# A change to a kernel

A Trainium2 kernel in raw Bass. Each change is traced through the code before it is run; then its result is given, and at the end why.

## The inputs

From the reference program:

~~~python
kernel_name = 'mk_gnn_resnorm_d1_gnn_r8_8d9e11'
_drawn_inputs = setup_inputs
def setup_inputs(seed: int=0):
    np.random.seed(seed)
    _w = jnp.asarray
    def _rec_inputs():
        import jax
        import jax.numpy as jnp
        _gk = jax.random.key(seed)
        x = -0.000202 + 1 * jax.random.normal(jax.random.fold_in(_gk, 1), (6250, 256), jnp.float32)
        src = jax.random.randint(jax.random.fold_in(_gk, 2), (200000,), 0, 6250, jnp.int32)
        dst = jax.random.randint(jax.random.fold_in(_gk, 3), (200000,), 0, 6250, jnp.int32)
        _o = jnp.argsort(dst, stable=True)
        src = src[_o]
        dst = dst[_o]
        return (x, src, dst)
    x, src, dst = _rec_inputs()
    def _L0_gnn_setup():
        import jax, jax.numpy as jnp
        import numpy as np
        N_NODES = 3125
        N_EDGES = 50000
        D = 256
        key = jax.random.key(seed)
        k1, k2, k3, k4, k5 = jax.random.split(key, 5)
        feat = jax.random.normal(k1, (N_NODES, D), dtype=jnp.float32)
        src = jax.random.randint(k2, (N_EDGES,), 0, N_NODES, dtype=jnp.int32)
        dst = jax.random.randint(k3, (N_EDGES,), 0, N_NODES, dtype=jnp.int32)
        a = float(np.sqrt(6.0 / (D + D)))
        W1 = jax.random.uniform(k4, (D, D), minval=-a, maxval=a, dtype=jnp.float32)
        W2 = jax.random.uniform(k5, (D, D), minval=-a, maxval=a, dtype=jnp.float32)
        b = jnp.zeros((D,), dtype=jnp.float32)
        return {'feat': feat, 'W1': W1, 'W2': W2, 'b': b, 'src': src, 'dst': dst}
    _L0_gnn_all = _L0_gnn_setup()
    _L0_gnn_in = {k: v for k, v in _L0_gnn_all.items() if k in ('W1', 'W2', 'b')}
    del _L0_gnn_all
    return {'x': x, 'src': src, 'dst': dst, 'L0_gnn_W1': _L0_gnn_in['W1'], 'L0_gnn_W2': _L0_gnn_in['W2'], 'L0_gnn_b': _L0_gnn_in['b']}
def setup_inputs(seed=0):
    import zlib
    import numpy as np
    out = dict(_drawn_inputs(seed))
    spreads = {'L0_gnn_b': (0.0, 0.8)}
    factors = {'L0_gnn_W2': 5.306}
    for name, (base, spread) in spreads.items():
        noise = np.random.default_rng([zlib.crc32(name.encode()), seed]).standard_normal(out[name].shape)
        drawn = base * np.exp(spread * noise) if base else spread * noise
        out[name] = jnp.asarray(drawn.astype(out[name].dtype))
    for name, factor in factors.items():
        out[name] = (out[name] * factor).astype(out[name].dtype)
    return out
~~~

## The kernel

This version passes the check below. Parts that the changes do not touch are left out, as marked.

~~~python
from contextlib import ExitStack
import concourse.bass as bass
from concourse import mybir
F32 = mybir.dt.float32
BF16 = mybir.dt.bfloat16
I32 = mybir.dt.int32
U16 = mybir.dt.uint16
F16 = mybir.dt.float16
ALU = mybir.AluOpType
ACT = mybir.ActivationFunctionType
AX_X = mybir.AxisListType.X
P = 128
TILES = 8
RING = 4
QUARTERS = 4
W = 48
NEAR = 4
LAG = 2
LEAD = 2
GATHER_BLOCKS = 23
LIST_N = 4
LIST_T = 2
LISTS_W = 2
KEY_RING = 4
EROW = 64
PAD_ID = 8191
PARTS = 3
X_CHUNKS = 7
HT = 16
UNROLL = 20
FIRST_TURNS = 2
HI_RING = 4
STEP_LEAD = 8
SIGN_GROUPS = (4, 9, 14, 19)
HIGH_ON_ACT = (1, 3, 4, 6)
LOW_ON_DVE = ()
SPAN = 7
BATCH = 4
SLOTS = 8
def build(nc, x, src, dst, w1, w2, bias, out):
    N, D = x.shape
    E = src.shape[0]
    H = D // P
    BLOCKS = -(-N // P)
    BG = GATHER_BLOCKS
    BD = BLOCKS - BG
    ROWS_LAST = N - (BLOCKS - 1) * P
    HIST_GROUPS = -(-E // (P * HT * UNROLL)) * UNROLL
    GROUPS = BG * QUARTERS + 1
    TC = -(-HIST_GROUPS * HT // P)
    TT = TC * P
    GT = -(-(GROUPS + 1) // QUARTERS) * QUARTERS * TILES
    FULL_CHUNKS = E // (P * P)
    REST_ROWS, REST_EDGES = divmod(E - FULL_CHUNKS * P * P, P)
    BC = BLOCKS // X_CHUNKS
    WN = LISTS_W * LIST_N
    WT = LISTS_W * LIST_T
    WB = P // WN
    WQ = WB // QUARTERS
    SETS = -(-BD * WB * LISTS_W // P)
    WE = LIST_T * P
    WROWS = WE // EROW
    ND0 = BG * P
    LKEYS = LIST_N * BLOCKS
    KEYS = LISTS_W * LKEYS
    TAB = SETS * P * LIST_T
    assert TAB >= (BD * WB + 2 * WQ) * WT and SETS * LIST_N < P and E % EROW == 0
    ROW_CHUNKS = TC * P // EROW
    SET_N = P * LIST_N
    assert SET_N & (SET_N - 1) == 0
    TAKEN = GROUPS * TILES + SETS * WE + GROUPS
    y_dram = nc.dram_tensor("y_parts", [BLOCKS * P, PARTS * D], BF16, kind="Internal").ap()
    ctx = ExitStack()
    with ctx:
        def sb(name, shape, dt):
            return ctx.enter_context(nc.sbuf_tensor(name, shape, dt))
        def sem(name):
            return ctx.enter_context(nc.semaphore(name))
# ... lines 79 to 110 left out
        with ph1:
            def sb1(name, shape, dt):
                return ph1.enter_context(nc.sbuf_tensor(name, shape, dt))
# ... lines 114 to 141 left out
            WWORDS = 2 * SETS * WE
# ... lines 143 to 145 left out
            free = words[:, 3 * WWORDS:].bitcast(F32)
            in_group = free[:, 0:GROUPS * TILES]
            in_window = free[:, GROUPS * TILES:GROUPS * TILES + SETS * WE]
            half_lo = words[:, -TT:].bitcast(F32)
            lo_step = words[:, -TT - HT * P:-TT].bitcast(BF16).rearrange("p (k t n) -> p k t n", k=2, t=HT)
            taken = free[:, GROUPS * TILES + SETS * WE:].bitcast(BF16)[:, 0:TAKEN]
            in_reach = words[0:1, -TT - HT * P - 3 * P:].bitcast(F32)[:, 0:GROUPS]
            assert GROUPS <= P and 3 * WWORDS + GROUPS * TILES + SETS * WE + TAKEN // 2 + 1 <= (
                BLOCKS * (PARTS * D + 2) // 2 - TT - HT * P - 3 * P)
            differ = words[:, -TT - HT * P - P:-TT - HT * P].bitcast(F32)
# ... lines 156 to 164 left out
            def ps1(name, shape):
                return ph1.enter_context(nc.psum_tensor(name, shape, F32))
# ... lines 167 to 172 left out
            total_ps = base_ps
            batches = [(s, c, min(4, TC - c)) for s in (1, 0) for c in range(0, TC, 4)]
            DST_BATCHES = len(batches) // 2
            assert UNROLL % HI_RING == 0 and (UNROLL - len(SIGN_GROUPS)) % 2 == 0 and len(SIGN_GROUPS) % 2 == 0
            assert SIGN_GROUPS[0] >= STEP_LEAD - HI_RING and all(b >= a + STEP_LEAD for a, b in
                                                                 zip(SIGN_GROUPS, SIGN_GROUPS[2:] + tuple(q + UNROLL for q in SIGN_GROUPS)))
            with nc.Block() as block:
                @block.sync
                def _(sp):
# ... lines 182 to 201 left out
                    for c in range(X_CHUNKS):
                        if c + 1 in LOW_ON_DVE:
                            sp.wait_ge(s_lo_dve, sum(i <= c + 1 for i in LOW_ON_DVE))
                        else:
                            sp.wait_ge(s_lo3, sum(i + 1 not in LOW_ON_DVE for i in range(c + 1)))
                        sp.dma_start(y_dram[c * BC * P:(c + 1) * BC * P, :].rearrange("(c p) d -> p c d", p=P),
                                     yp_1[:, c * BC:(c + 1) * BC, 0:PARTS * D]
# ... lines 209 to 211 left out
                def _(pool):
# ... lines 213 to 221 left out
                    nc.gpsimd.iota(thr_i[:, :], pattern=[[SET_N, SETS]], base=ND0, channel_multiplier=LIST_N)
                    nc.gpsimd.iota(held_i[0:1, :], pattern=[[P, GT // TILES // QUARTERS], [0, QUARTERS]], base=-LAG * P,
                                   channel_multiplier=0)
                    nc.gpsimd.iota(iota_i[:, :], pattern=[[1, LKEYS]], base=0, channel_multiplier=0)
# ... lines 226 to 245 left out
                    GE = GROUPS * TILES
                    m = [0]
                    def link(ins):
                        m[0] += 1
                        ins.then_inc(s_mask, 1)
                        pool.wait_ge(s_mask, m[0])
                    def within(mask, values, low, high):
                        link(nc.gpsimd.tensor_scalar(mask, values, low, high, ALU.max, ALU.min))
                        link(nc.gpsimd.tensor_tensor(mask, mask, values, ALU.subtract))
                        link(nc.gpsimd.tensor_scalar(mask, mask, 0.0, None, ALU.is_equal))
                    pool.wait_ge(s_near1, 1)
                    within(in_reach[:, :], near[0:1, 0:GROUPS], float(P), float(NEAR * P))
                    pool.wait_ge(s_rel, 1)
                    within(in_group[:, :], rel[:, 0:GE], 0.0, float(W - 1))
# ... lines 260 to 267 left out
                    for c in range(X_CHUNKS):
                        if c + 1 not in LOW_ON_DVE:
                            pool.wait_ge(s_mid, c + 1)
                            b = slice(c * BC, (c + 1) * BC)
# ... lines 272 to 274 left out
                def _(dve):
                    n = [0]
                    def link(ins):
                        n[0] += 1
                        ins.then_inc(s_setup, 1)
                        dve.wait_ge(s_setup, n[0])
# ... lines 281 to 301 left out
                    SHARE = ROW_CHUNKS // 2
# ... lines 303 to 319 left out
                    def factor_hots(j, q):
                        g = j * UNROLL + q
                        for k, n, hots in ((1, BLOCKS, hi_hot1), (0, P, lo_hot1)):
                            if k == 0 and q in SIGN_GROUPS:
                                continue
                            dve.wait_ge(s_hist, g + (1 if k == 1 else HI_RING - 1))
                            half = q % HI_RING if k == 1 else sum(i not in SIGN_GROUPS for i in range(q)) % 2
                            last = nc.vector.tensor_tensor(hots[:, half, :, :], iota_x[:, 0:n, :],
                                                           lohi[:, k, bass.ds(g * HT, HT)].unsqueeze(1)
                                                           .to_broadcast([P, n, HT]), ALU.is_equal)
                        last.then_inc(s_hot1, 1)
                    with nc.vector.Fori(0, FIRST_TURNS) as j:
                        for q in range(UNROLL):
                            factor_hots(j, q)
                    nc.vector.tensor_scalar(idx_tab[:, :], srcT[:, 0:GT], float(N - 1), None, ALU.min)
                    dve.wait_ge(s_basep, 1)
                    link(nc.vector.tensor_tensor(near[0:1, :], base_ps[0:1, 0:GT // TILES], held[0:1, :], ALU.subtract))
                    nc.vector.sem_inc(s_near1, 1)
                    nc.vector.tensor_scalar(base_i[0:1, :], near[0:1, :], 0.0, float(NEAR * P), ALU.max, ALU.min)
                    nc.vector.tensor_tensor(rel[:, :].rearrange("p (g t) -> p g t", t=TILES),
                                            dstT[:, 0:GT].rearrange("p (g t) -> p g t", t=TILES),
# ... lines 341 to 345 left out
                    for s in range(SETS):
                        last = nc.vector.tensor_scalar(wkey[:, 0, s, :], wedge[:, 1, s, :], thr[:, s:s + 1],
                                                       float(LIST_N), ALU.subtract, ALU.min)
                    link(last)
                    link(nc.vector.tensor_scalar(wkey[:, 0, :, :], wkey[:, 0, :, :], -1.0, float(BLOCKS),
# ... lines 351 to 358 left out
                    link(nc.vector.reduce_sum(total[0:1, :], total_ps[0:1, :], axis=AX_X))
                    nc.vector.tensor_scalar(general[0:1, :], total[0:1, :], float(E + GROUPS), None,
                                            ALU.not_equal).then_inc(s_flag, 1)
                    dve.wait_ge(s_histall, 1)
# ... lines 363 to 371 left out
                    for c in range(X_CHUNKS):
                        if c not in HIGH_ON_ACT:
                            for b in range(c * BC, (c + 1) * BC):
                                last = nc.vector.tensor_scalar(yp[:, b, 0, :], xs[:, b, :], rs[:, b:b + 1], None,
                                                               ALU.mult)
                            last.then_inc(s_hi, 1)
                            dve.wait_ge(s_hi, sum(i not in HIGH_ON_ACT for i in range(c + 1)))
                        else:
                            dve.wait_ge(s_hi_act, sum(i in HIGH_ON_ACT for i in range(c + 1)))
                        for b in range(c * BC, (c + 1) * BC):
# ... lines 382 to 405 left out
                    def steps(j):
                        for at, q in enumerate(SIGN_GROUPS):
                            g = j * UNROLL + q
                            act.wait_ge(s_hist, g - (STEP_LEAD - HI_RING - 1))
                            for t in range(HT):
                                last = nc.scalar.activation(lo_step[:, at % 2, t, :], iota_b[:, :], ACT.Sign,
                                                            bias=half_lo[:, bass.ds(g * HT + t, 1)])
                            last.then_inc(s_step, 1)
# ... lines 414 to 441 left out
                def _(pe):
                    pe.wait_ge(s_const, 1)
                    for b, (k, c, m) in enumerate(batches):
                        pe.wait_ge(s_edgef if k else s_edgef_src, 1)
                        if b >= 2:
                            pe.wait_ge(s_trc, b - 1)
# ... lines 448 to 465 left out
                    def histogram(j, q):
                        g = j * UNROLL + q
                        pe.wait_ge(s_hot1, g + 1)
                        if q in SIGN_GROUPS:
                            at = SIGN_GROUPS.index(q)
                            pe.wait_ge(s_step, j * len(SIGN_GROUPS) + (at + 1))
                        half = sum(i not in SIGN_GROUPS for i in range(q)) % 2
                        for t in range(HT):
                            if q in SIGN_GROUPS:
                                last = nc.tensor.matmul(step_ps[:, 0:BLOCKS], lo_step[:, at % 2, t, :],
                                                        hi_hot1[:, q % HI_RING, :, t], start=False, stop=False)
                            else:
                                last = nc.tensor.matmul(hist_ps[:, 0:BLOCKS], lo_hot1[:, half, :, t],
                                                        hi_hot1[:, q % HI_RING, :, t], start=False, stop=False)
# ... lines 480 to 500 left out
                    for at in range(0, TAKEN, 512):
                        n = min(512, TAKEN - at)
                        last = nc.tensor.matmul(total_ps[0:1, 0:n], ones_b[:, :], taken[:, at:at + n],
                                                start=(at == 0), stop=(at + n == TAKEN))
# ... lines 505 to 510 left out
        with ph2:
            def sb2(name, shape, dt):
                return ph2.enter_context(nc.sbuf_tensor(name, shape, dt))
            def ps2(name, shape, dt=F32):
                return ph2.enter_context(nc.psum_tensor(name, shape, dt))
# ... lines 516 to 551 left out
            s_grp = sem("s_grp")
            s_acc = sem("s_acc")
            s_spread = sem("s_spread")
            s_lo = sem("s_lo")
# ... lines 556 to 559 left out
            s_gb = sem("s_gb")
            s_near = sem("s_near")
            s_g0 = sem("s_g0")
            def pair(name):
                return [sem(f"{name}0"), sem(f"{name}1")]
# ... lines 565 to 568 left out
            CW = H * W
            STEPS = max(BG, BD - LEAD) + LAG
            LOOP = (LAG + 1, min(BG, BD - LEAD))
            SPLIT = [0] + [BLOCKS * i // (WB - 1) for i in range(WB)]
            def parts_of(j):
                if not isinstance(j, int):
                    return (QUARTERS, True, True, True, True)
                c = j + LEAD
                return (max(0, min(QUARTERS, GROUPS - j * QUARTERS)) if j >= 0 else 0, c < BD, 1 <= c <= BD,
                        LAG <= j < BG + LAG, LAG <= c < BD + LAG)
            def run(engine, step):
                for j in range(-LEAD, LOOP[0]):
                    step(j)
                with engine.Fori(*LOOP) as j:
                    step(j)
                for j in range(LOOP[1], STEPS):
                    step(j)
            def landed(j, q):
                return (j * (QUARTERS // RING) + (q // RING + 1)) * (16 * TILES)
            def turn(j, k):
                n = j - LAG + 1 - LEAD if k == 1 else j - LAG + 2 + LEAD
                return max(1, min(n, (BD, BG)[k] + 1)) if isinstance(j, int) else n
            def block_of(j, k):
                return j - LAG + k * BG
            with nc.Block() as block:
                @block.sync
                def _(sp):
                    def load(j, k):
                        b = block_of(j, k)
                        n = ROWS_LAST if isinstance(b, int) and b == BLOCKS - 1 else P
                        sp.dma_start(xb[0:n, k, :], x[bass.ds(b * P, n), :]).then_inc(s_xb[k], 16)
                    def finish(j, k, more):
                        b = block_of(j, k)
                        n = ROWS_LAST if isinstance(b, int) and b == BLOCKS - 1 else P
                        sp.wait_ge(s_o[k], j - LAG + 1)
                        sp.dma_start(out[bass.ds(b * P, n), :], o_sb[0:n, :]).then_inc(s_out[k], 16)
                        if more:
                            load(j + 1, k)
                        sp.wait_ge(s_out[k], (j - LAG) * 16 + 16)
                        sp.sem_inc(s_stored[k], 1)
                    def step(j):
                        for k in (1, 0):
                            if parts_of(j)[3 + k]:
                                finish(j + k * LEAD, k, not isinstance(j, int) or parts_of(j + 1)[3 + k])
                    def steps():
                        load(LAG, 1)
                        load(LAG, 0)
                        for k in range(2):
                            sp.sem_inc(s_stored[k], 1)
                        for j in range(LAG - LEAD, LAG):
                            step(j)
                        with nc.sync.Fori(LAG, LOOP[1]) as j:
                            step(j)
                        for j in range(LOOP[1], STEPS):
                            step(j)
                    steps()
                @block.gpsimd
                def _(pool):
                    def gathers(j, q):
                        pool.wait_ge(s_idx, j * QUARTERS + (q + 1))
                        nc.gpsimd.nop(nofuse=True)
                        pool.wait_ge(s_grp, j * QUARTERS + (q + 1))
                        nc.gpsimd.nop(nofuse=True)
                        for t in range(TILES):
                            nc.gpsimd.indirect_dma_start(
                                out=y_rows[:, q % RING, t, :], out_offset=None, in_=y_dram[:, :],
                                in_offset=bass.IndirectOffsetOnAxis(ap=idx8[:, q % RING, t:t + 1], axis=0)
                            ).then_inc(s_rows[q % RING], 16)
# ... lines 637 to 642 left out
                    nc.gpsimd.nop(nofuse=True)
                    with nc.gpsimd.Fori(0, GROUPS // QUARTERS) as j:
                        for q in range(QUARTERS):
                            gathers(j, q)
                    for g in range(GROUPS // QUARTERS * QUARTERS, GROUPS):
                        gathers(g // QUARTERS, g % QUARTERS)
                @block.scalar
                def _(act):
                    def copy_idx(j, q):
                        nc.scalar.copy(idx8[:, q % RING, :], idx_tab[:, bass.ds((j * QUARTERS + q) * TILES, TILES)]
                                       ).then_inc(s_idx, 1)
                    def spread(Q):
                        act.wait_ge(s_lo, Q + 1)
                        nc.scalar.copy(spread_lo[:, :, :],
                                       lo_tab[:, bass.ds(Q * (WQ * WT), WQ * WT)].unsqueeze(2)
                                       .to_broadcast([P, WQ * WT, P])).then_inc(s_spread, 1)
                    def keep_counts(j, i):
                        act.wait_ge(s_win, j * WB + (i + 3))
                        if i == 0:
                            act.wait_ge(s_dense, j + 1)
                        at = counts[:, bass.ds(j % 2, 1), :, i * WN:(i + 1) * WN].rearrange("p o s d -> p (o s) d")
                        nc.scalar.copy(at, win_ps[:, i % 2, 0:KEYS].rearrange("p (d s) -> p s d", s=BLOCKS)
                                       ).then_inc(s_cnt, 1)
                    def block_sums(j):
                        act.wait_ge(s_near, j)
                        act.wait_ge(s_g0, j - LAG + 1)
                        nc.scalar.copy(gb[:, :, :], gT[:, bass.ds((j % 2) * H, H), 0:P]).then_inc(s_gb, 1)
                        nc.scalar.copy(cb[0:1, :], cnt[0:1, bass.ds(j % 2, 1), 0:P].rearrange("p o n -> p (o n)")
                                       ).then_inc(s_gb, 1)
                    def copy_uvT(j, k):
                        act.wait_ge(s_uvT[k], j - LAG + 2)
                        act.wait_ge(s_prod[1 - k], turn(j, k))
                        nc.scalar.copy(uvT[:, :, :], uvT_ps[:, :].rearrange("p (h n) -> p h n", n=P)
                                       ).then_inc(s_uvc[k], 1)
                    def row_norm(j, k):
                        act.wait_ge(s_emb[k], j - LAG + 2)
                        nc.scalar.activation(ysum[:, k, :], emb[:, k, :], ACT.Square, accum_out=ss[:, k:k + 1]
                                             ).then_inc(s_sq[k], 1)
                        act.wait_ge(s_sq[k], j - LAG + 1)
                        nc.scalar.activation(nrm[:, k:k + 1], ss[:, k:k + 1], ACT.Sqrt).then_inc(s_norm[k], 1)
                    def row_std(j, k):
                        act.wait_ge(s_var[k], j - LAG + 1)
                        nc.scalar.activation(std[:, k:k + 1], veps[:, k:k + 1], ACT.Sqrt).then_inc(s_std[k], 1)
                    def step(j):
                        groups, windows, _, end0, end1 = parts_of(j)
                        c = j + LEAD
                        more = not isinstance(j, int) or c + 1 < BD
                        for q in range(QUARTERS):
                            for i in range(WQ):
                                if (q, i) == (2, 0) and end1:
# ... lines 693 to 705 left out
                                if (q, i) == (1, 2) and end0:
                                    copy_uvT(j, 0)
                                if i == 1 and windows and (q < QUARTERS - 1 or more):
                                    spread(c * QUARTERS + (q + 2))
                            if not isinstance(j, int) or 0 <= j and j * QUARTERS + q + RING < GROUPS:
                                act.wait_ge(s_rows[q % RING], landed(j, q))
                                copy_idx(j, q + RING)
# ... lines 713 to 718 left out
                def _(pe):
                    def group(j, q):
                        g = j * QUARTERS + q
                        pe.wait_ge(s_rows[q % RING], landed(j, q))
                        pe.wait_ge(s_hot, g + 1)
                        pe.wait_ge(s_acc, g + 1)
                        for h in range(H):
                            for t in range(TILES):
                                for m in range(PARTS):
                                    at = m * D + h * P
                                    nc.tensor.matmul(grp_ps[:, q % 2, h * W:(h + 1) * W], y_rows[:, q % RING, t, at:at + P],
                                                     hot[:, q % 2, t, :], start=(t == 0 and m == 0),
                                                     stop=(t == TILES - 1 and m == PARTS - 1))
                        for t in range(TILES):
                            last = nc.tensor.matmul(grp_ps[0:1, q % 2, CW:CW + W], ones_b[:, :], hot[:, q % 2, t, :],
                                                    start=(t == 0), stop=(t == TILES - 1))
                        last.then_inc(s_grp, 1)
                    def window(j, i):
                        if i % WQ == 0:
                            pe.wait_ge(s_lo, j * QUARTERS + (i // WQ + 2))
                        pe.wait_ge(s_key, j * WB + (i + 1))
                        pe.wait_ge(s_cnt, j * WB + (i + 1))
                        for t in range(WT):
                            at = t // LIST_T * LKEYS
                            last = nc.tensor.matmul(win_ps[:, i % 2, at:at + LKEYS],
                                                    lo_hot[:, (i // WQ) % 2, (i % WQ) * WT + t, :],
                                                    key_hot[:, i % KEY_RING, t, :],
                                                    start=(t % LIST_T == 0), stop=(t % LIST_T == LIST_T - 1))
                        last.then_inc(s_win, 1)
                    def product(j, i):
                        if i == 1:
                            if isinstance(j, int) and j == 1:
                                pe.wait_ge(s_zero, 1)
                            pe.wait_ge(s_cnt, j * WB + 2)
                            pe.wait_ge(s_uv[1], j)
                        for s in range(SPLIT[i], SPLIT[i + 1]):
                            lhsT = counts[:, bass.ds((j + 1) % 2, 1), s, :].rearrange("p o d -> p (o d)")
                            for m in range(PARTS) if s > 0 else reversed(range(PARTS)):
                                n = D + 1 if m == PARTS - 1 else D
                                last = nc.tensor.matmul(g_ps[:, 1, 0:n], lhsT, yp_1[:, s, m * D:m * D + n],
                                                        start=(s == 0 and m == PARTS - 1),
                                                        stop=(s == BLOCKS - 1 and m == PARTS - 1))
                        if i == WB - 1:
                            last.then_inc(s_dense, 1)
                    def turn_sums(j):
                        pe.wait_ge(s_gb, 2 * (j - LAG) + 2)
                        pe.wait_ge(s_uv[0], j - LAG + 1)
                        for h in range(H):
                            nc.tensor.transpose(g_ps[:, 0, h * P:(h + 1) * P], gb[:, h, :], ident[:, :])
                        nc.tensor.matmul(g_ps[:, 0, D:D + 1], cb[0:1, :], ones_b[0:1, 0:1],
                                         start=True, stop=True).then_inc(s_g0, 1)
                    def turn_uv(j, k):
                        pe.wait_ge(s_uv[k], j - LAG + 2)
                        pe.wait_ge(s_uvc[1 - k], turn(j, k))
                        for i in range(2):
                            for h in range(H):
                                last = nc.tensor.transpose(uvT_ps[:, (i * H + h) * P:(i * H + h + 1) * P],
                                                           uv[:, i, h * P:(h + 1) * P], ident[:, :])
                        last.then_inc(s_uvT[k], 1)
                    def weights(j, k):
                        pe.wait_ge(s_uvc[k], j - LAG + 2)
                        pe.wait_ge(s_emb[1 - k], turn(j, k))
                        for i, w in enumerate((w1_sb, w2_sb)):
                            for h in range(H):
                                last = nc.tensor.matmul(emb_ps[:, 0:D], uvT[:, i * H + h, :], w[:, h, :],
                                                        start=(i == 0 and h == 0), stop=(i == 1 and h == H - 1))
                        last.then_inc(s_prod[k], 1)
                    def step(j):
                        groups, windows, products, end0, end1 = parts_of(j)
                        c = j + LEAD
                        for q in range(QUARTERS):
                            if q < groups:
                                group(j, q)
                            for i in range(q * WQ, (q + 1) * WQ):
                                if windows:
                                    window(c, i)
                                if products:
                                    product(c, i)
                                if i == WQ - 1 and end0:
                                    turn_sums(j)
                                if i == 2 and end1:
                                    turn_uv(c, 1)
                                if i == WQ and end1:
                                    weights(c, 1)
                                if i == WQ + 1 and end0:
                                    turn_uv(j, 0)
                                if i == 2 * WQ - 1 and end0:
                                    weights(j, 0)
                    nc.tensor.sem_inc(s_grp, RING)
                    nc.tensor.sem_inc(s_win, 2)
                    nc.tensor.sem_inc(s_dense, 2)
                    nc.tensor.sem_inc(s_g0, 1)
                    for k in range(2):
                        nc.tensor.sem_inc(s_uvT[k], 1)
                        nc.tensor.sem_inc(s_prod[k], 1)
                    run(nc.tensor, step)
                @block.vector
                def _(dve):
                    def one_hots(j, q):
                        g = j * QUARTERS + q
                        dve.wait_ge(s_grp, g + (RING - 1))
                        nc.vector.tensor_tensor(hot[:, q % 2, :, :],
                                                iota_f[:, 0:W].unsqueeze(1).to_broadcast([P, TILES, W]),
                                                rel[:, bass.ds(g * TILES, TILES)].unsqueeze(2).to_broadcast([P, TILES, W]),
                                                ALU.is_equal).then_inc(s_hot, 1)
                    def accumulate(j, g, half):
                        if isinstance(g, int) and g == 0:
                            dve.wait_ge(s_zero, 1)
                        base = nc.vector.value_load(base_i[0:1, bass.ds(g, 1)], min_val=0, max_val=NEAR * P)
                        dve.wait_ge(s_grp, g + (RING + 1))
                        at = gT[:, bass.ds((j % 2) * H, H), bass.ds(base, W)]
                        nc.vector.tensor_tensor(at, at, grp_ps[:, half, 0:CW].rearrange("p (h w) -> p h w", h=H), ALU.add)
                        at = cnt[0:1, bass.ds(j % 2, 1), bass.ds(base, W)].rearrange("p o w -> p (o w)")
                        nc.vector.tensor_tensor(at, at, grp_ps[0:1, half, CW:CW + W], ALU.add).then_inc(s_acc, 1)
                        dve.wait_ge(s_acc, g + 3)
                    def move_on(j):
                        if not isinstance(j, int) or j > LAG:
                            dve.wait_ge(s_gb, 2 * (j - LAG))
                        keep = (NEAR - 1) * P + W
                        new, old = bass.ds((j % 2) * H, H), bass.ds(((j + 1) % 2) * H, H)
                        nc.vector.tensor_copy(gT[:, new, 0:keep], gT[:, old, P:P + keep])
                        nc.vector.tensor_copy(gT[:, new, keep:], zeros[:, :, :])
                        new, old = bass.ds(j % 2, 1), bass.ds((j + 1) % 2, 1)
                        nc.vector.tensor_copy(cnt[0:1, new, 0:keep], cnt[0:1, old, P:P + keep])
                        nc.vector.tensor_copy(cnt[0:1, new, keep:], zeros[0:1, 0:1, :]).then_inc(s_near, 1)
                        dve.wait_ge(s_near, j)
                    def place_hots(Q, half):
                        dve.wait_ge(s_spread, Q + 1)
                        if not isinstance(Q, int) or Q > 1:
                            dve.wait_ge(s_win, Q * WQ - (WQ - 2))
                        nc.vector.tensor_tensor(lo_hot[:, half, :, :],
                                                iota_h[:, 0:P].unsqueeze(1).to_broadcast([P, WQ * WT, P]),
                                                spread_lo[:, :, :], ALU.is_equal).then_inc(s_lo, 1)
                    def key_hots(j, i):
                        if not isinstance(j, int) or j * WB + i >= KEY_RING:
                            dve.wait_ge(s_win, j * WB + (i + 3 - KEY_RING))
                        for t in range(WT):
                            last = nc.vector.tensor_scalar(key_hot[:, i % KEY_RING, t, :], iota_h[:, :],
                                                           key_tab[:, bass.ds((j * WB + i) * WT + t, 1)], None,
                                                           ALU.is_equal)
                        last.then_inc(s_key, 1)
                    def sums(j, k):
                        b = block_of(j, k)
                        if k == 0:
                            dve.wait_ge(s_g0, j - LAG + 2)
                        else:
                            dve.wait_ge(s_dense, j + 1)
                        dve.wait_ge(s_xb[k], (j - LAG) * 16 + 16)
                        dve.wait_ge(s_uvT[1 - k], turn(j, k))
                        nc.vector.tensor_scalar(has[:, k:k + 1], g_ps[:, k, D:D + 1], 0.0, None, ALU.is_gt)
                        nc.vector.scalar_tensor_tensor(out=uv[:, 0, :], in0=g_ps[:, k, 0:D],
                                                       scalar=rs[:, bass.ds(b, 1)], in1=xb[:, k, :],
                                                       op0=ALU.mult, op1=ALU.add)
                        nc.vector.scalar_tensor_tensor(out=uv[:, 1, :], in0=g_ps[:, k, 0:D],
                                                       scalar=rs[:, bass.ds(b, 1)], in1=xb[:, k, :],
                                                       op0=ALU.mult, op1=ALU.mult).then_inc(s_uv[k], 1)
                    LINKS = 8
                    def link(ins, j, k, at):
                        ins.then_inc(s_v[k], 1)
                        dve.wait_ge(s_v[k], (j - LAG) * LINKS + at)
                    def embed(j, k):
                        dve.wait_ge(s_prod[k], j - LAG + 2)
                        link(nc.vector.scalar_tensor_tensor(out=emb[:, k, :], in0=emb_ps[:, 0:D], scalar=has[:, k:k + 1],
                                                            in1=bias_sb[:, :], op0=ALU.mult, op1=ALU.add), j, k, 1)
                        nc.vector.scalar_tensor_tensor(out=emb[:, k, :], in0=emb[:, k, :], scalar=0.01,
                                                       in1=emb[:, k, :], op0=ALU.mult, op1=ALU.max).then_inc(s_emb[k], 1)
                    def residual(j, k):
                        dve.wait_ge(s_norm[k], j - LAG + 1)
                        link(nc.vector.tensor_scalar(nrm[:, k:k + 1], nrm[:, k:k + 1], 1e-12, None, ALU.max), j, k, 2)
                        link(nc.vector.reciprocal(inv[:, k:k + 1], nrm[:, k:k + 1]), j, k, 3)
                        link(nc.vector.scalar_tensor_tensor(out=ysum[:, k, :], in0=emb[:, k, :], scalar=inv[:, k:k + 1],
                                                            in1=xb[:, k, :], op0=ALU.mult, op1=ALU.add), j, k, 4)
                        link(nc.vector.bn_stats(stats[:, k, :], ysum[:, k, :]), j, k, 5)
                        nc.vector.nop(nofuse=True)
                        link(nc.vector.bn_aggr(mv[:, k, :], stats[:, k, :]), j, k, 6)
                        nc.vector.tensor_scalar(veps[:, k:k + 1], mv[:, k, 1:2], 1e-5, None, ALU.add).then_inc(s_var[k], 1)
                    def layer_norm(j, k):
                        dve.wait_ge(s_std[k], j - LAG + 1)
                        link(nc.vector.reciprocal(rstd[:, k:k + 1], std[:, k:k + 1]), j, k, 7)
                        dve.wait_ge(s_stored[1 - k], turn(j, k))
                        nc.vector.tensor_scalar(o_sb[:, :], ysum[:, k, :], mv[:, k, 0:1], rstd[:, k:k + 1],
                                                ALU.subtract, ALU.mult).then_inc(s_o[k], 1)
                        nc.vector.sem_inc(s_v[k], 1)
                    def step(j):
                        groups, windows, _, end0, end1 = parts_of(j)
                        c = j + LEAD
                        for q in range(QUARTERS):
                            i = q * WQ
                            if windows:
                                key_hots(c, i)
                            if q < groups:
                                one_hots(j, q + 1)
                            if q == 1 and end0:
                                sums(j, 0)
                            if windows:
                                key_hots(c, i + 1)
                            if q == 0 and end1:
                                sums(c, 1)
                            if q == 3 and end1:
                                layer_norm(c, 1)
                            if q == 3 and end0:
                                residual(j, 0)
                            if windows:
                                key_hots(c, i + 2)
                            if windows and (q < QUARTERS - 1 or not isinstance(j, int) or c + 1 < BD):
                                place_hots(c * QUARTERS + (q + 1), (q + 1) % 2)
                            if not isinstance(j, int) or 0 < j * QUARTERS + q <= GROUPS:
                                accumulate(j - 1 if q == 0 else j, j * QUARTERS + q - 1, (q + 1) % 2)
                            if q == 0 and (not isinstance(j, int) or j > 0):
                                move_on(j)
                            if q == 2 and end1:
                                residual(c, 1)
                            if q == 2 and end0:
                                embed(j, 0)
                            if windows:
                                key_hots(c, i + 3)
                            if q == 1 and end1:
                                embed(c, 1)
                            if q == 3 and end0:
                                layer_norm(j, 0)
                    nc.vector.sem_inc(s_acc, 2)
                    nc.vector.sem_inc(s_lo, 1)
                    nc.vector.sem_inc(s_cnt, 2)
                    for k in range(2):
                        nc.vector.sem_inc(s_uv[k], 1)
                        nc.vector.sem_inc(s_uvc[k], 1)
                        nc.vector.sem_inc(s_emb[k], 1)
                    one_hots(0, 0)
                    place_hots(0, 0)
                    run(nc.vector, step)
        ph3 = ExitStack()
        with ph3:
            def sb3(name, shape, dt):
                return ph3.enter_context(nc.sbuf_tensor(name, shape, dt))
            def ps3(name, shape):
                return ph3.enter_context(nc.psum_tensor(name, shape, F32))
            PASSES = BLOCKS // SPAN
            NODES = SPAN * P
            LISTS = next(n for n in range(P, 0, -1) if E % n == 0 and E // n % (SLOTS * BATCH) == 0)
            EDGES = E // LISTS
            TURNS = EDGES // (SLOTS * BATCH)
            BATCHES = TURNS * SLOTS
            LINKS3 = 8
            assert PASSES * SPAN == BLOCKS
            p_src = sb3("p_src", [P, EDGES], I32)
            p_dsti = sb3("p_dsti", [P, EDGES], I32)
            p_dst = sb3("p_dst", [P, EDGES], F32)
            p_iotai = sb3("p_iotai", [P, NODES], I32)
            p_iota = sb3("p_iota", [P, NODES], F16)
            p_zeros = sb3("p_zeros", [P, D + 1], BF16)
            p_rownum = sb3("p_rownum", [P, SLOTS, BATCH], I32)
            p_rows = sb3("p_rows", [P, SLOTS, BATCH, PARTS * D], BF16)
            p_hot = sb3("p_hot", [P, 2, BATCH, NODES], F16)
            p_x = sb3("p_x", [P, D], F32)
            p_has = sb3("p_has", [P, 1], F32)
            p_uv = sb3("p_uv", [P, 2, D], F32)
            p_uvT = sb3("p_uvT", [P, 2 * H, P], F32)
            p_emb = sb3("p_emb", [P, D], F32)
            p_y = sb3("p_y", [P, D], F32)
            p_out = sb3("p_out", [P, D], F32)
            p_ss = sb3("p_ss", [P, 1], F32)
            p_norm = sb3("p_norm", [P, 1], F32)
            p_inv = sb3("p_inv", [P, 1], F32)
            p_stats = sb3("p_stats", [P, 6], F32)
            p_mv = sb3("p_mv", [P, 2], F32)
            p_veps = sb3("p_veps", [P, 1], F32)
            p_std = sb3("p_std", [P, 1], F32)
            p_rstd = sb3("p_rstd", [P, 1], F32)
            sum_ps = ps3("sum_ps", [P, SPAN, 512])
            turn_ps = ps3("turn_ps", [P, 512])
            q_pad = sem("q_pad"); q_edges = sem("q_edges"); q_iota = sem("q_iota"); q_setup = sem("q_setup")
            q_zeros = sem("q_zeros")
            q_num = sem("q_num")
            q_rows = [sem(f"q_rows{b}") for b in range(SLOTS)]
            q_hot = sem("q_hot")
            q_batch = sem("q_batch")
            q_move = sem("q_move")
            q_sums = sem("q_sums")
            q_x = sem("q_x"); q_uv = sem("q_uv"); q_turned = sem("q_turned"); q_uvT = sem("q_uvT")
            q_prod = sem("q_prod"); q_emb = sem("q_emb"); q_sq = sem("q_sq"); q_norm = sem("q_norm")
            q_v = sem("q_v"); q_var = sem("q_var"); q_std = sem("q_std"); q_out = sem("q_out")
            q_done = sem("q_done"); q_stored = sem("q_stored")
            def run_passes(engine, one_pass):
                with engine.Fori(0, PASSES - 1) as p:
                    one_pass(p)
                one_pass(PASSES - 1)
            def run_batches(engine, p, batch):
                with engine.Fori(0, TURNS) as t:
                    for b in range(SLOTS):
                        batch(p * TURNS + t, (p * TURNS + t) * SLOTS + b, b, t)
            def rows_of(p, i):
                return ROWS_LAST if isinstance(p, int) and p * SPAN + i == BLOCKS - 1 else P
            def when_general(engine):
                flag = engine.value_load(general[0:1, 0:1], min_val=0, max_val=1)
                return engine.If(flag > 0)
            with nc.Block() as block:
                @block.sync
                def _(sp):
                    with when_general(nc.sync):
                        sp.wait_ge(q_pad, 1)
                        sp.dma_start(p_src[0:LISTS, :], src.rearrange("(q e) -> q e", e=EDGES)).then_inc(q_edges, 16)
                        sp.dma_start(p_dsti[0:LISTS, :], dst.rearrange("(q e) -> q e", e=EDGES)).then_inc(q_edges, 16)
                        sp.wait_ge(q_edges, 32)
                        def stores(p):
                            for i in range(SPAN):
                                at = p * (SPAN * P) + i * P
                                n = rows_of(p, i)
                                sp.dma_start(p_x[0:n, :], x[bass.ds(at, n), :]).then_inc(q_x, 16)
                                sp.wait_ge(q_out, p * SPAN + (i + 1))
                                sp.dma_start(out[bass.ds(at, n), :], p_out[0:n, :]).then_inc(q_done, 16)
                                sp.wait_ge(q_done, (p * SPAN + (i + 1)) * 16)
                                sp.sem_inc(q_stored, 1)
                        sp.sem_inc(q_stored, 1)
                        run_passes(nc.sync, stores)
                @block.gpsimd
                def _(pool):
                    with when_general(nc.gpsimd):
                        nc.gpsimd.memset(p_src[:, :], 0)
                        nc.gpsimd.memset(p_dsti[:, :], PAD_ID)
                        nc.gpsimd.memset(p_x[:, :], 0.0)
                        nc.gpsimd.drain().then_inc(q_pad, 1)
                        nc.gpsimd.iota(p_iotai[:, :], pattern=[[1, NODES]], base=0,
                                       channel_multiplier=0).then_inc(q_iota, 1)
                        def gathers(turn, n, slot, t):
                            pool.wait_ge(q_num, n + 1)
                            nc.gpsimd.nop(nofuse=True)
                            pool.wait_ge(q_batch, n + 1)
                            nc.gpsimd.nop(nofuse=True)
                            for k in range(BATCH):
                                nc.gpsimd.indirect_dma_start(
                                    out=p_rows[:, slot, k, :], out_offset=None, in_=y_dram[:, :],
                                    in_offset=bass.IndirectOffsetOnAxis(ap=p_rownum[:, slot, k:k + 1], axis=0)
                                ).then_inc(q_rows[slot], 16)
# ... lines 1052 to 1056 left out
                        def numbers(turn, n, slot, t):
                            act.wait_ge(q_batch, n + 1)
                            nc.scalar.copy(p_rownum[:, slot, :],
                                           p_src[:, bass.ds(t * (SLOTS * BATCH) + slot * BATCH, BATCH)]
                                           ).then_inc(q_num, 1)
# ... lines 1062 to 1079 left out
                        def batch(turn, n, slot, t):
                            pe.wait_ge(q_rows[slot], turn * (16 * BATCH) + 16 * BATCH)
                            pe.wait_ge(q_hot, n + 1)
                            for k in range(BATCH):
                                for i in range(SPAN):
                                    lhsT = p_hot[:, slot % 2, k, i * P:(i + 1) * P]
                                    for m in range(PARTS):
                                        nc.tensor.matmul(sum_ps[:, i, 0:D], lhsT, p_rows[:, slot, k, m * D:(m + 1) * D],
                                                         start=False, stop=False, skip_group_check=True)
                                    last = nc.tensor.matmul(sum_ps[:, i, D:D + 1], lhsT, ones_b[:, :],
                                                            start=False, stop=False, skip_group_check=True)
                            last.then_inc(q_batch, 1)
# ... lines 1092 to 1121 left out
                        def one_hots(turn, n, slot, t):
                            dve.wait_ge(q_batch, n + (SLOTS - 1))
                            for k in range(BATCH):
                                last = nc.vector.tensor_scalar(
                                    p_hot[:, slot % 2, k, :], p_iota[:, :],
                                    p_dst[:, bass.ds(t * (SLOTS * BATCH) + (slot * BATCH + k), 1)], None, ALU.is_equal)
                            last.then_inc(q_hot, 1)
                        def link(ins, n, at):
                            ins.then_inc(q_v, 1)
                            dve.wait_ge(q_v, n * LINKS3 + at)
# ... lines 1132 to 1178 left out
_INS = ['x', 'src', 'dst', 'L0_gnn_W1', 'L0_gnn_W2', 'L0_gnn_b']
def kernel(**inputs):
# ... lines 1181 to 1186 left out
    for name in _INS:
        a = _np.ascontiguousarray(inputs[name])
        arrays[f"in_{name}_dram"] = a
        args.append(nc.dram_tensor(f"in_{name}_dram", a.shape, _mybir.dt.from_np(a.dtype), kind="ExternalInput").ap())
    shape = tuple(inputs['x'].shape)
    args.append(nc.dram_tensor("out_0_dram", shape, _mybir.dt.float32, kind="ExternalOutput").ap())
# ... lines 1193 to 1196 left out
~~~

## The check

Each version is built for the chip and then run in the instruction-level simulator with its race detector on. The run must end, and the outputs must be finite and agree with the reference within bounds. A version can fail by a data race, a semaphore race, a deadlock, NaN or inf, wrong values, a read of memory that it has not written, or a refusal by the build. The simulator fills memory that was never written with NaN and refuses most reads of bytes that still belong to an earlier tile.

## Change 1, to the kernel above

~~~diff
--- before.py
+++ after.py
@@ -826,14 +826,17 @@
                             dve.wait_ge(s_zero, 1)
                         base = nc.vector.value_load(base_i[0:1, bass.ds(g, 1)], min_val=0, max_val=NEAR * P)
                         dve.wait_ge(s_grp, g + (RING + 1))
+                        dve.wait_ge(s_acc, g + 2)
+                        if not isinstance(j, int) or j > 0:
+                            dve.wait_ge(s_near, j)
                         at = gT[:, bass.ds((j % 2) * H, H), bass.ds(base, W)]
                         nc.vector.tensor_tensor(at, at, grp_ps[:, half, 0:CW].rearrange("p (h w) -> p h w", h=H), ALU.add)
                         at = cnt[0:1, bass.ds(j % 2, 1), bass.ds(base, W)].rearrange("p o w -> p (o w)")
                         nc.vector.tensor_tensor(at, at, grp_ps[0:1, half, CW:CW + W], ALU.add).then_inc(s_acc, 1)
-                        dve.wait_ge(s_acc, g + 3)
                     def move_on(j):
                         if not isinstance(j, int) or j > LAG:
                             dve.wait_ge(s_gb, 2 * (j - LAG))
+                        dve.wait_ge(s_acc, (min(j * QUARTERS, GROUPS) if isinstance(j, int) else j * QUARTERS) + 2)
                         keep = (NEAR - 1) * P + W
                         new, old = bass.ds((j % 2) * H, H), bass.ds(((j + 1) % 2) * H, H)
                         nc.vector.tensor_copy(gT[:, new, 0:keep], gT[:, old, P:P + keep])
@@ -841,7 +844,6 @@
                         new, old = bass.ds(j % 2, 1), bass.ds((j + 1) % 2, 1)
                         nc.vector.tensor_copy(cnt[0:1, new, 0:keep], cnt[0:1, old, P:P + keep])
                         nc.vector.tensor_copy(cnt[0:1, new, keep:], zeros[0:1, 0:1, :]).then_inc(s_near, 1)
-                        dve.wait_ge(s_near, j)
                     def place_hots(Q, half):
                         dve.wait_ge(s_spread, Q + 1)
                         if not isinstance(Q, int) or Q > 1:
@@ -924,14 +926,14 @@
                                 place_hots(c * QUARTERS + (q + 1), (q + 1) % 2)
                             if not isinstance(j, int) or 0 < j * QUARTERS + q <= GROUPS:
                                 accumulate(j - 1 if q == 0 else j, j * QUARTERS + q - 1, (q + 1) % 2)
-                            if q == 0 and (not isinstance(j, int) or j > 0):
-                                move_on(j)
                             if q == 2 and end1:
                                 residual(c, 1)
                             if q == 2 and end0:
                                 embed(j, 0)
                             if windows:
                                 key_hots(c, i + 3)
+                            if q == 0 and (not isinstance(j, int) or j > 0):
+                                move_on(j)
                             if q == 1 and end1:
                                 embed(c, 1)
                             if q == 3 and end0:
~~~

### Trace

1. The hunks, in order.
 - `accumulate`, start: adds `wait_ge(s_acc, g + 2)` and, unless j is the int 0 or less, `wait_ge(s_near, j)`. These guard `gT` and `cnt`.
 - `accumulate`, end: drops `wait_ge(s_acc, g + 3)`.
 - `move_on`, start: adds a wait on `s_acc` for `min(4j, GROUPS) + 2` (dynamic j: `4j + 2`).
 - `move_on`, end: drops `wait_ge(s_near, j)`.
 - `step`: `move_on(j)` at q == 0 goes behind `key_hots(c, i + 3)`.

2. Sizes. BLOCKS = 49, BG = 23, BD = 26, GROUPS = 93, WN = 8, WB = 16, WQ = 4. LOOP = (3, 23) and STEPS = 26, so j is an int in -2..2, dynamic in 3..22 and an int in 23..25. `s_acc` starts at 2 through `sem_inc(s_acc, 2)`, and accumulate g raises it to g+3. `s_near` starts at 0, and move_on(j), j = 1..25, raises it to j.

3. Does each accumulate see its predecessor's sum? The Trainium skill says that the DRAIN does not make a VectorE read-after-write safe, so a semaphore is needed. g=0 waits for 2, which the initial increment gives, and for `s_zero`. g=1 waits for 3, which accumulate 0 gives. Middle trip g=40 waits for 42, given by g=39. The last, g=92, waits for 94, given by g=91. The increment sits on the `cnt` add, issued after the `gT` add on the strict FIFO queue, as before. The read-modify-write chain is ordered by `wait_ge(s_acc, g + 2)`.

4. Does accumulate see the moved half? At q=0 the call passes j-1: for j=1, accumulate(0, 3) skips the near wait and uses half 0, which no move has touched. At j=1, q=1, accumulate(1, 4) waits for `s_near` 1, from move_on(1). At j=10, q=0, g=39 waits for 9; q=1, g=40 waits for 10, issued at the preceding q. j=23, q=1, g=92 waits for 23. Each demanded increment precedes its wait in DVE order, so none can block.

5. Does move_on read finished sums? move_on(1) waits for 6, which accumulate g=3 gives. move_on(10) waits for 42, given by g=39, issued before it in the same q == 0. move_on(23) waits for 94, given by g=91. move_on(24): min(96, 93) + 2 = 95, given by g=92. move_on(25) also waits for 95. No wait exceeds the count; the `min` closes the tail.

6. Are consecutive moves ordered, now that the trailing `s_near` wait is gone? For j up to 24, an accumulate that waited for move j-1 lies between and is covered by the `s_acc` wait: move_on(24) needs g=92, which needed near 23. Between move_on(24) and move_on(25) no accumulate runs, since 96 > 93. Does move_on(25) read half 0 while move_on(24) still writes it? It waits for `s_gb` 2*(25-2) = 46. block_sums runs for j = 2..24, with two increments each, so 46 needs block_sums(24). That one starts with `act.wait_ge(s_near, j)`, j = 24. The path runs move_on(24), ScalarE, `s_gb`, move_on(25), so this pair is ordered transitively. The calls of block_sums are in left-out lines; its range follows from `turn_sums` demanding `2 * (j - LAG) + 2` under end0.

7. Write-after-read for move_on(2), which has no `s_gb` wait: it overwrites half 0, read by move_on(1). Its wait for `s_acc` 10 needs g=7, whose chain goes through g=4, which waited for near 1. Closed. Later halves read by ScalarE remain guarded by `s_gb`.

8. Can the later place of move_on deadlock? key_hots(c, 3) waits for `s_win` 16c + 3 + 3 - 4 = 16c + 2. Earlier in the same q=0, place_hots(4c+1) waits for (4c+1)*4 - 2 = 16c + 2, the same value. So no new condition stands before move_on. Its consumer on DVE, sums(j, 0), waits for `s_g0` at q=1, after move_on has been issued. sums(c, 1) at q=0 preceded move_on before the change also. No cycle is added.

9. Other users: PE reuse of `grp_ps` still waits for `s_acc` g+1, and the increment is unmoved. `value_load` reads `base_i`, which phase 2 never writes, so its place before the waits is harmless. `s_acc` and `s_near` are raised only by DVE in order, so no wait can be met by a foreign increment. key_hots writes `key_hot`, disjoint from `gT` and `cnt`. After move_on(25), DVE still runs layer_norm(27, 1) with its waits; nothing reads the last `gT`.

10. No fault was found. The riskiest access is move_on(25) reading what move_on(24) wrote; `dve.wait_ge(s_gb, 2 * (j - LAG))` closes it together with `act.wait_ge(s_near, j)`. The forecast is a pass.

Verdict before the run: it passes the check (chance of passing: 92 in 100).

### Result

The version passed the check.

## Why change 1 passed

A near version deadlocked:

~~~text
DeadlockException: Deadlock detected!
simulate(): machine quiescent with 9 timeline(s) still parked — deadlock:
  The program has branches, so an instruction said to be still to come may never run.
  Core 0: DVE is stuck at I-9450 (TensorCopy, kernel.py:842): s_acc (Sem154) is 95 and must be >= 98. Everything found on this core that adds to it has run; DVE I-9341 (TensorTensor, kernel.py:835) is the last in program order.
  Core 0: ACT is stuck at I-4155 (EventSemaphore, just before kernel.py:669): s_near (Sem162) is 23 and must be >= 24. DVE I-9453 (TensorCopy, kernel.py:846) would add 1, but comes 3 instructions after I-9450, where DVE is stuck; 1 more instruction would add to it.
[cut]
~~~

From that version to this one:

~~~diff
--- before.py
+++ after.py
@@ -837,5 +837,5 @@
                         if not isinstance(j, int) or j > LAG:
                             dve.wait_ge(s_gb, 2 * (j - LAG))
-                        dve.wait_ge(s_acc, j * QUARTERS + 2)
+                        dve.wait_ge(s_acc, (min(j * QUARTERS, GROUPS) if isinstance(j, int) else j * QUARTERS) + 2)
                         keep = (NEAR - 1) * P + W
                         new, old = bass.ds((j % 2) * H, H), bass.ds(((j + 1) % 2) * H, H)
~~~

The easiest place to break is the new `s_acc` wait in `move_on`, at the tail. Moves run for j = 1 to 25, but GROUPS is 93, so the last accumulate is g = 92. From a start of 2, that leaves `s_acc` at 95. The formula `j * QUARTERS + 2` is right up to j = 23, where it gives 94, but at j = 24 it asks for 98. The near version did exactly this: DVE stood at `s_acc` 95, needing 98, with every increment spent. ACT then waited for `s_near` 24, which only the blocked move could give. `min(j * QUARTERS, GROUPS)` turns 98 into 95, which g = 92 gives; move 25 also asks for 95.

The rule comes from the code and the message: a wait must not exceed the increments that can come.

The ordering also holds. The Trainium skill's VectorE page says that the DRAIN does not make a same-engine read after write safe. Here `dve.wait_ge(s_acc, g + 2)` orders the adds, `dve.wait_ge(s_near, j)` orders an add behind its move, and the capped wait orders a move behind its adds. Between moves 24 and 25, where no add stands and the trailing `s_near` wait is gone, the order runs through ACT: `s_near` 24, then `s_gb` 46.

On a chip. No chip run of this version is shown, and a pass in the simulator leaves that open.

The trace in hindsight. Step 5 decided it: it computed `min(96, 93) + 2 = 95` for move 24 and matched it to g = 92, the value at which the near version's DVE stood. Step 6 left one doubt, since the calls of `block_sums` are in left-out lines; it inferred j up to 24 from `turn_sums`. The near version's message shows ACT waiting for `s_near` 24, which fits `block_sums(24)`, and the pass shows that move 25's wait for `s_gb` 46 is met. Step 9's claim that `base_i` is not written in phase 2 rests on the printed lines alone.

To carry over. When a wait on a step-based count moves to the head of a routine that runs past the last producing step, compute its target for each tail step against the final semaphore value. Where a trailing wait is removed, find what orders two calls with no work between them.
